# A change to a kernel

A Trainium2 kernel in raw Bass for eight cores. Each change is traced through the code before it is run; then its result is given, and at the end why.

## The inputs

From the reference program:

~~~python
kernel_name = 'mk_conv_seq_d1_conv_nchw512_6cd7ee'
_drawn_inputs = setup_inputs
def setup_inputs(seed: int = 0):
    np.random.seed(seed)
    _w = jnp.asarray
    def _rec_inputs():
        import jax
        import jax.numpy as jnp
        _gk = jax.random.key(seed)
        x = -9.26e-05 + 0.9999 * jax.random.normal(jax.random.fold_in(_gk, 1), (8, 512, 96, 96), jnp.float32)
        return x
    x = _rec_inputs()
    def _L0_conv_setup():
        import jax, jax.numpy as jnp
        import numpy as np
        C = 512
        CQK = C // 8
        key = jax.random.key(seed)
        ks = jax.random.split(key, 8)
        x = jax.random.normal(ks[0], (8, C, 96, 96), dtype=jnp.float32)
        wq = jax.random.normal(ks[1], (CQK, C), dtype=jnp.float32) * 0.02
        bq = jnp.zeros((CQK,), dtype=jnp.float32)
        wk = jax.random.normal(ks[2], (CQK, C), dtype=jnp.float32) * 0.02
        bk = jnp.zeros((CQK,), dtype=jnp.float32)
        wv = jax.random.normal(ks[3], (C, C), dtype=jnp.float32) * 0.02
        bv = jnp.zeros((C,), dtype=jnp.float32)
        gamma = jnp.ones((1,), dtype=jnp.float32) * 0.5
        return {'x': x, 'wq': wq, 'bq': bq, 'wk': wk, 'bk': bk, 'wv': wv, 'bv': bv, 'gamma': gamma}
    _L0_conv_all = _L0_conv_setup()
    _L0_conv_in = {k: v for k, v in _L0_conv_all.items() if k in ('wq', 'bq', 'wk', 'bk', 'wv', 'bv', 'gamma', )}
    del _L0_conv_all
    return {
        "x": x,
        "L0_conv_wq": _L0_conv_in["wq"],
        "L0_conv_bq": _L0_conv_in["bq"],
        "L0_conv_wk": _L0_conv_in["wk"],
        "L0_conv_bk": _L0_conv_in["bk"],
        "L0_conv_wv": _L0_conv_in["wv"],
        "L0_conv_bv": _L0_conv_in["bv"],
        "L0_conv_gamma": _L0_conv_in["gamma"],
    }
def setup_inputs(seed=0):
    import zlib
    import numpy as np
    out = dict(_drawn_inputs(seed))
    spreads = {'L0_conv_bq': (0.0, 0.299), 'L0_conv_bk': (0.0, 0.8), 'L0_conv_bv': (0.0, 0.1)}
    factors = {}
    for name, (base, spread) in spreads.items():
        noise = np.random.default_rng([zlib.crc32(name.encode()), seed]).standard_normal(out[name].shape)
        drawn = base * np.exp(spread * noise) if base else spread * noise
        out[name] = jnp.asarray(drawn.astype(out[name].dtype))
    for name, factor in factors.items():
        out[name] = (out[name] * factor).astype(out[name].dtype)
    return out
~~~

## The kernel

This version passes the check below.

~~~python
from contextlib import ExitStack
import concourse.bass as bass
from concourse import mybir
ALU = mybir.AluOpType
ACT = mybir.ActivationFunctionType
AX_X = mybir.AxisListType.X
F32 = mybir.dt.float32
F32R = mybir.dt.float32r
P = 128
def build(nc, x_cols, x_pix, x_grp, wqk_t, bqk, wv_t, bv, gamma, out):
    C, W, H = x_cols.shape
    CQK = wqk_t.shape[1] // 2
    KT = C // P
    L = H
    PIX = H * W
    LINES = 4
    UP = LINES * L
    COLS = W // LINES
    ROWS = H // LINES
    UNITS = COLS + ROWS
    TURNED = 5
    AHEAD = 5
    EARLY = 3
    FIRST = 2
    BLOCK = 32
    TERMS = 3
    assert H == W and 2 * CQK == P and C % P == 0 and W % LINES == 0 and UP <= 512 and LINES == KT == 4
    x_blocks = x_grp.rearrange("(k p) g w j -> p k (g w j)", p=P)
    x_col_blocks = x_cols.rearrange("(k p) w h -> p k (w h)", p=P)
    out_blocks = out.rearrange("(k p) g w j -> p k (g w j)", p=P)
    wv_tiles = wv_t.rearrange("(k p) c -> p k c", p=P)
    with ExitStack() as ctx:
        def sb(name, shape, dt=F32, stack=ctx):
            return stack.enter_context(nc.sbuf_tensor(name, shape, dt))
        def ps(name):
            return ctx.enter_context(nc.psum_tensor(name, [P, 512], F32))
        def sem(name):
            return ctx.enter_context(nc.semaphore(name))
        with ExitStack() as columns_only:
            wqk_hi = sb("wqk_hi", [P, KT, P], F32R, columns_only)
            wqk_lo = sb("wqk_lo", [P, KT, P], F32R, columns_only)
            x_hi = sb("x_hi", [P, KT, UP], F32R, columns_only)
            x_lo = sb("x_lo", [P, KT, UP], F32R, columns_only)
            arrivals = sb("arrivals", [P, KT * C], F32, columns_only)
            qk_line = sb("qk_line", [P, UP], F32, columns_only)
            probs_turned_odd = sb("probs_turned_odd", [L, LINES, L], F32, columns_only)
            probs_odd = sb("probs_odd", [L, LINES, L], F32, columns_only)
        wv_hi = sb("wv_hi", [P, KT, C], F32R)
        wv_lo = sb("wv_lo", [P, KT, C], F32R)
        y_hi = sb("y_hi", [P, KT, UP], F32R)
        y_lo = sb("y_lo", [P, KT, UP], F32R)
        sb("beyond_columns", [P, KT * C + 3 * UP - 2 * KT * UP])
        x_in = arrivals[:, 0:KT * UP].rearrange("p (k n) -> p k n", k=KT)
        wqk_raw = arrivals[:, KT * UP:KT * (UP + P)].rearrange("p (k c) -> p k c", k=KT)
        wv_raw = arrivals[:, :].rearrange("p (k c) -> p k c", k=KT)
        y = sb("y", [P, KT, PIX])
        qk = sb("qk", [P, PIX])
        x_early = [None] + [y[:, :, t * UP:(t + 1) * UP] for t in range(1, EARLY + 1)]
        k_line = sb("k_line", [P, UP])
        x_turned = sb("x_turned", [L, TURNED, C])
        probs_even = sb("probs_even", [L, LINES, L])
        probs_turned_even = sb("probs_turned_even", [L, LINES, L])
        small = sb("small", [P, 2 + 2 * KT + 3 * LINES])
        bqk_col = small[:, 0:1]
        gamma_col = small[:, 1:2]
        bv_col = small[:, 2:2 + KT]
        bias_col = small[:, 2 + KT:2 + 2 * KT]
        neg_max, row_sum, row_inv = [
            small[0:L, 2 + 2 * KT + LINES * n:2 + 2 * KT + LINES * (n + 1)] for n in range(3)]
        v_ps = [ps("v_ps%d" % m) for m in range(KT)]
        y_ps = [ps("y_ps0"), ps("y_ps1"), ps("y_ps2")]
        score_banks = [ps("score_bank"), v_ps[1]]
        qk_ps = [bank[:, 0:UP] for bank in (v_ps[0], y_ps[2])]
        score_ps = [bank[0:L, 0:UP].rearrange("h (j g) -> h j g", j=LINES) for bank in score_banks]
        place = [u % 2 if u <= COLS + 1 else 0 for u in range(UNITS)]
        scores_of = [score_ps[n] for n in place]
        probs_of = [[probs_even, probs_odd][n] for n in place]
        turned_of = [[probs_turned_even, probs_turned_odd][n] for n in place]
        def unit_before(u):
            return next((n for n in range(u - 1, -1, -1) if place[n] == place[u]), None)
        y_bank = [[y_ps[0], y_ps[1], v_ps[2], v_ps[3]][line % 4] if line < W else y_ps[line % 3]
                  for line in range(W + H)]
        def line_before(line):
            return next((n for n in range(line - 1, -1, -1) if y_bank[n] is y_bank[line]), None)
        def y_tile(line):
            return y_bank[line][:, 0:KT * L].rearrange("p (k g) -> p k g", k=KT)
        def y_by_group(line):
            return y_bank[line][:, 0:KT * L].rearrange("p (k g j) -> p k g j", k=KT, j=LINES)
        wqk_in, small_in = sem("wqk_in"), sem("small_in")
        wv_in = [sem("wv_in%d" % k) for k in range(KT)]
        x_arrived = [sem("x_arrived%d" % k) for k in range(KT)]
        x_early_in = [None] + [[sem("x_early_in%d_%d" % (t, k)) for k in range(KT)] for t in range(1, EARLY + 1)]
        turned_in = [sem("turned_in%d" % n) for n in range(TURNED)]
        rest_in = [sem("rest_in0"), sem("rest_in1")]
        out_stored = sem("out_stored")
        proj_done, scores_done, mix_done = sem("proj_done"), sem("scores_done"), sem("mix_done")
        y_used, v_done = sem("y_used"), sem("v_done")
        wv_hi_done = sem("wv_hi_done")
        x_hi_done, qk_out, exp_done, row_staged, y_hi_done = (
            sem("x_hi_done"), sem("qk_out"), sem("exp_done"), sem("row_staged"), sem("y_hi_done"))
        wqk_hi_done, wqk_lo_done = sem("wqk_hi_done"), sem("wqk_lo_done")
        first_x_lo_done, bias_done = sem("first_x_lo_done"), sem("bias_done")
        pad_zeroed = sem("pad_zeroed")
        max_done, inv_done, probs_done, turn_done = (
            sem("max_done"), sem("inv_done"), sem("probs_done"), sem("turn_done"))
        column_staged, out_done = sem("column_staged"), sem("out_done")
        odd_y_out, y_out = sem("odd_y_out"), sem("y_out")
        def y_taken(line):
            if line < W:
                return (odd_y_out if line % 2 else y_out), line // 2 + 1
            return y_out, W // 2 + line - W + 1
        wv_scaled, wv_lo_done = sem("wv_scaled"), sem("wv_lo_done")
        x_lo_done, y_lo_done = sem("x_lo_done"), sem("y_lo_done")
        def x_split(t, k):
            if t < FIRST:
                return first_x_lo_done, t * KT + k + 1
            return x_lo_done, (t - FIRST) * KT + k + 1
        def x_of(t):
            return x_early[t] if 1 <= t <= EARLY else x_in
        def row_pixels(row, n):
            return slice(row * W, (row + n) * W)
        def group(g):
            return row_pixels(g * LINES, LINES)
        def y_column(line):
            return y[:, :, :].rearrange("p k (g w j) -> p k g w j", w=W, j=LINES)[:, :, :, line, :]
        def y_row(row):
            return y[:, :, group(row // LINES)].rearrange("p k (w j) -> p k w j", j=LINES)[:, :, :, row % LINES]
        def by_columns(t, unit):
            return t.rearrange("p (h w) -> p w h", w=W)[:, unit * LINES:(unit + 1) * LINES, :]
        block = ctx.enter_context(nc.Block())
        @block.sync
        def _(sp):
            def load_x(t, k):
                if t >= 1:
                    before = t - 1 if t > EARLY + 1 else 0
                    sp.wait_ge(*x_split(before, k))
                sp.dma_start(x_in[:, k, :], x_col_blocks[:, k, t * UP:(t + 1) * UP]).then_inc(x_arrived[k], 16)
            def load_early_x(t, k):
                sp.dma_start(x_early[t][:, k, :], x_col_blocks[:, k, t * UP:(t + 1) * UP])\
                  .then_inc(x_early_in[t][k], 16)
            def load_turned(line):
                if line >= TURNED:
                    sp.wait_ge(mix_done, line - TURNED + 1)
                pixels = x_pix[:, line, :] if line < W else x_pix[line - W, :, :]
                sp.dma_start(x_turned[:, line % TURNED, :], pixels).then_inc(turned_in[line % TURNED], 16)
            def load_wv(k):
                sp.wait_ge(*x_split(COLS - 1, KT - 1))
                sp.dma_start(wv_raw[:, k, :], wv_tiles[:, k, :]).then_inc(wv_in[k], 16)
            def load_rest(g):
                sp.wait_ge(y_lo_done, (g + 1) * KT)
                sp.dma_start(y[:, :, group(g)], x_blocks[:, :, group(g)]).then_inc(rest_in[g % 2], 16)
            sp.dma_start(wqk_raw, wqk_t.rearrange("(k p) c -> p k c", p=P)).then_inc(wqk_in, 16)
            for k in range(KT):
                load_x(0, k)
            for k in range(KT - 1):
                load_early_x(1, k)
            sp.dma_start(bqk_col, bqk).then_inc(small_in, 16)
            sp.dma_start(bv_col, bv).then_inc(small_in, 16)
            sp.dma_start(gamma_col, gamma.to_broadcast([P, 1])).then_inc(small_in, 16)
            load_early_x(1, KT - 1)
            for k in range(KT):
                load_early_x(2, k)
            for n in range(LINES):
                load_early_x(3, n)
                load_turned(n)
            load_turned(LINES)
            for k in range(KT):
                load_x(EARLY + 1, k)
            for t in range(COLS):
                for j in range(LINES):
                    load_turned(t * LINES + j + TURNED)
                    if t == 0 and j == LINES - 1:
                        for k in range(KT):
                            load_x(AHEAD, k)
                    elif 1 <= t < COLS - AHEAD:
                        load_x(t + AHEAD, j)
                    if t + AHEAD == COLS + 1:
                        load_wv(j)
            for g in range(-2, ROWS):
                for j in range(LINES):
                    if g >= 0 and j == LINES - 1:
                        for m in range(KT):
                            if m % 2 == 1 or g == ROWS - 1:
                                ms = slice(m, m + 1) if g == ROWS - 1 else slice(m - 1, m + 1)
                                sp.wait_ge(out_done, g * KT + m + 1)
                                sp.dma_start(out_blocks[:, ms, group(g)],
                                             y[:, ms, group(g)]).then_inc(out_stored, 16)
                    line = (COLS + g + 2) * LINES + j + TURNED
                    if line < UNITS * LINES:
                        load_turned(line)
                    if g == 0 and j == 0:
                        load_rest(0)
                if 0 <= g < ROWS - 1:
                    load_rest(g + 1)
            sp.wait_ge(out_stored, 16 * (2 * (ROWS - 1) + KT))
        @block.tensor
        def _(pe):
            def project(t, ks=range(KT)):
                for k in ks:
                    if t >= 2 and k == 0:
                        pe.wait_ge(qk_out, t - 1)
                    for n, (w, xs) in enumerate([(wqk_hi, x_hi), (wqk_lo, x_hi), (wqk_hi, x_lo)]):
                        if t == 0 and k == 0 and n < TERMS - 1:
                            pe.wait_ge([wqk_hi_done, wqk_lo_done][n], 1)
                        if n == 0:
                            pe.wait_ge(x_hi_done, t * KT + k + 1)
                        if n == TERMS - 1:
                            pe.wait_ge(*x_split(t, k))
                        mm = pe.matmul(qk_ps[t % 2], w[:, k, :], xs[:, k, :], start=(k == 0 and n == 0),
                                       stop=(k == KT - 1 and n == TERMS - 1))
                    mm.then_inc(proj_done, 1)
            def scores(u):
                if u == 0:
                    pe.wait_ge(pad_zeroed, 1)
                if unit_before(u) is not None:
                    pe.wait_ge(exp_done, unit_before(u) + 1)
                if u < COLS:
                    pe.wait_ge(column_staged, u + 1)
                else:
                    pe.wait_ge(row_staged, u - COLS + 1)
                for j in range(LINES):
                    line = slice(j * L, (j + 1) * L)
                    q_over_k = qk_line[:, line] if u < COLS else qk[:, row_pixels((u - COLS) * LINES + j, 1)]
                    mm = pe.matmul(scores_of[u][:, j, :], q_over_k, k_line[:, line], start=True, stop=True)
                mm.then_inc(scores_done, 1)
            def mix(u, j):
                line = u * LINES + j
                if j == 0:
                    pe.wait_ge(turn_done, u + 1)
                pe.wait_ge(turned_in[line % TURNED], (line // TURNED + 1) * 16)
                if line_before(line) is not None:
                    pe.wait_ge(*y_taken(line_before(line)))
                for k in range(KT):
                    mm = pe.matmul(y_tile(line)[:, k, :], x_turned[:, line % TURNED, k * P:(k + 1) * P],
                                   turned_of[u][:, j, :], start=True, stop=True)
                mm.then_inc(mix_done, 1)
            def values(g, k, m):
                if g == 0 and k == 0 and m == 0:
                    pe.wait_ge(wv_hi_done, KT)
                    pe.wait_ge(wv_lo_done, KT)
                if k == 0 and g >= 1:
                    pe.wait_ge(out_done, (g - 1) * KT + m + 1)
                for n, (w, ys) in enumerate([(wv_hi, y_hi), (wv_lo, y_hi), (wv_hi, y_lo)]):
                    if m == 0 and n == 0:
                        pe.wait_ge(y_hi_done, g * KT + k + 1)
                    if m == 0 and n == TERMS - 1:
                        pe.wait_ge(y_lo_done, g * KT + k + 1)
                    mm = pe.matmul(v_ps[m][:, 0:UP], w[:, k, m * P:(m + 1) * P], ys[:, k, :],
                                   start=(k == 0 and n == 0), stop=(k == KT - 1 and n == TERMS - 1))
                if k == KT - 1:
                    mm.then_inc(v_done, 1)
                elif m == KT - 1:
                    mm.then_inc(y_used, 1)
            project(0)
            project(1, range(0, 2))
            scores(0)
            project(1, range(2, KT))
            project(2)
            for j in range(LINES):
                mix(0, j)
                if j == 0:
                    scores(1)
                else:
                    project(3, [j - 1])
            scores(2)
            project(3, [KT - 1])
            mix(1, 0)
            project(4, [0])
            mix(1, 1)
            project(4, range(1, KT))
            scores(3)
            mix(1, 2)
            mix(1, 3)
            for t in range(2, COLS):
                scores(t + 2)
                if t + 3 < COLS:
                    project(t + 3)
                for j in range(LINES):
                    mix(t, j)
            scores(COLS + 2)
            for u in range(COLS, COLS + 2):
                for j in range(LINES):
                    mix(u, j)
            for g in range(ROWS - 1):
                u = COLS + g + 2
                for k in range(KT):
                    for m in range(KT):
                        values(g, k, m)
                    if k == 0 and u + 1 < UNITS:
                        scores(u + 1)
                    if k >= 1 and u < UNITS:
                        mix(u, k - 1)
                if u < UNITS:
                    mix(u, LINES - 1)
            for m in range(KT):
                for k in range(KT):
                    values(ROWS - 1, k, m)
        @block.scalar
        def _(act):
            def split_x(t, k):
                if 1 <= t <= EARLY:
                    act.wait_ge(x_early_in[t][k], 16)
                else:
                    act.wait_ge(x_arrived[k], (t - EARLY + 1) * 16 if t > EARLY else 16)
                if t >= 1:
                    act.wait_ge(proj_done, (t - 1) * KT + k + 1)
                act.copy(x_hi[:, k, :], x_of(t)[:, k, :]).then_inc(x_hi_done, 1)
            def take_qk(t):
                act.wait_ge(proj_done, (t + 1) * KT)
                act.activation(by_columns(qk[:, :], t), qk_ps[t % 2].rearrange("p (w h) -> p w h", h=H), ACT.Identity,
                               bias=bqk_col).then_inc(qk_out, 1)
            def take_column(line):
                act.wait_ge(mix_done, line + 1)
                if line == 1:
                    act.wait_ge(*x_split(EARLY, KT - 1))
                act.copy(y_column(line), y_by_group(line)).then_inc(odd_y_out, 1)
            def split_wv(k):
                act.wait_ge(wv_scaled, k + 1)
                act.wait_ge(proj_done, COLS * KT)
                act.copy(wv_hi[:, k, :], wv_raw[:, k, :]).then_inc(wv_hi_done, 1)
            def stage_row(g):
                act.wait_ge(scores_done, COLS + g)
                act.copy(k_line[0:CQK, :], qk[CQK:P, group(g)]).then_inc(row_staged, 1)
            def exps(u):
                act.wait_ge(max_done, u + 1)
                if unit_before(u) is not None:
                    act.wait_ge(turn_done, unit_before(u) + 1)
                for j in range(LINES):
                    e = act.activation(probs_of[u][:, j, :], scores_of[u][:, j, :], ACT.Exp, bias=neg_max[:, j:j + 1],
                                       accum_out=row_sum[:, j:j + 1])
                e.then_inc(exp_done, 1)
                if COLS - 1 <= u < UNITS - 1:
                    stage_row(u + 1 - COLS)
            def split_y(g, k):
                act.wait_ge(*y_taken(W + (g + 1) * LINES - 1))
                if g >= 1 and k < KT - 1:
                    act.wait_ge(y_used, (g - 1) * (KT - 1) + k + 1)
                elif g >= 1:
                    act.wait_ge(v_done, g * KT)
                act.copy(y_hi[:, k, :], y[:, k, group(g)]).then_inc(y_hi_done, 1)
            for t in range(4):
                for k in range(KT):
                    if t == 1 and k == KT - 1:
                        act.wait_ge(small_in, 16 * 3)
                        take_qk(0)
                    split_x(t, k)
                    if t == 2 and k == 1:
                        exps(0)
                if t == 2:
                    take_qk(1)
                if t == 3:
                    take_qk(2)
                    exps(1)
            for t in range(COLS):
                if t >= 1:
                    take_column(t * LINES - 1)
                for k in range(KT):
                    if t + 4 < COLS:
                        split_x(t + 4, k)
                    if t == 0 and k == 1:
                        take_column(1)
                if t + 3 < COLS:
                    take_qk(t + 3)
                exps(t + 2)
                if t >= 1:
                    take_column(t * LINES + 1)
                if t >= COLS - 3:
                    split_wv(t - (COLS - 3))
            take_column(W - 1)
            exps(COLS + 2)
            split_wv(KT - 1)
            act.wait_ge(wv_lo_done, KT)
            for k in range(KT):
                split_y(0, k)
            for g in range(ROWS):
                u = COLS + g + 2
                for k in range(KT):
                    if g + 1 < ROWS:
                        split_y(g + 1, k)
                    if k == 0 and u + 1 < UNITS:
                        exps(u + 1)
        @block.vector
        def _(dve):
            def split_x(t, k):
                dve.wait_ge(x_hi_done, t * KT + k + 1)
                dve.tensor_tensor(x_lo[:, k, :], x_of(t)[:, k, :], x_hi[:, k, :].bitcast(F32), ALU.subtract)\
                    .then_inc(first_x_lo_done, 1)
            def stage_column(t):
                dve.wait_ge(qk_out, t + 1)
                if t >= 1:
                    dve.wait_ge(scores_done, t)
                dve.tensor_copy(qk_line[:, :].rearrange("p (w h) -> p w h", h=H), by_columns(qk[:, :], t))
                dve.tensor_copy(k_line[0:CQK, :].rearrange("p (w h) -> p w h", h=H), by_columns(qk[CQK:P, :], t))\
                   .then_inc(column_staged, 1)
            def row_max(u):
                dve.wait_ge(scores_done, u + 1)
                dve.tensor_reduce(neg_max, scores_of[u], AX_X, ALU.max, negate=True).then_inc(max_done, 1)
            def divide(u):
                dve.wait_ge(exp_done, u + 1)
                dve.reciprocal(row_inv, row_sum).then_inc(inv_done, 1)
                dve.wait_ge(inv_done, u + 1)
                dve.tensor_tensor(probs_of[u][:, :, :], probs_of[u][:, :, :],
                                  row_inv.rearrange("h (j o) -> h j o", o=1).to_broadcast([L, LINES, L]),
                                  ALU.mult).then_inc(probs_done, 1)
            def turn(u):
                if unit_before(u) is not None:
                    dve.wait_ge(mix_done, (unit_before(u) + 1) * LINES)
                dve.wait_ge(probs_done, u + 1)
                for a in range(0, L, BLOCK):
                    for b in range(0, L, BLOCK):
                        d = dve.transpose(turned_of[u][b:b + BLOCK, :, a:a + BLOCK],
                                          probs_of[u][a:a + BLOCK, :, b:b + BLOCK])
                d.then_inc(turn_done, 1)
            def take_column(line):
                dve.wait_ge(mix_done, line + 1)
                if line == 0:
                    dve.wait_ge(*x_split(EARLY, KT - 1))
                dve.tensor_copy(y_column(line), y_by_group(line)).then_inc(y_out, 1)
            def add_row(line):
                if line == W:
                    dve.wait_ge(*y_taken(W - 2))
                    dve.wait_ge(*y_taken(W - 1))
                dve.wait_ge(mix_done, line + 1)
                row = y_row(line - W)
                dve.tensor_tensor(row, y_tile(line), row, ALU.add).then_inc(y_out, 1)
            def take_output(g, m):
                if m == 0:
                    dve.wait_ge(rest_in[g % 2], (g // 2 + 1) * 16)
                dve.wait_ge(v_done, g * KT + m + 1)
                rest = y[:, m, group(g)]
                dve.scalar_tensor_tensor(out=rest, in0=v_ps[m][:, 0:UP], scalar=bias_col[:, m:m + 1], in1=rest,
                                         op0=ALU.add, op1=ALU.add).then_inc(out_done, 1)
            dve.wait_ge(wqk_in, 16)
            dve.tensor_copy(wqk_hi[:, :, :], wqk_raw).then_inc(wqk_hi_done, 1)
            dve.wait_ge(wqk_hi_done, 1)
            dve.tensor_tensor(wqk_lo[:, :, :], wqk_raw, wqk_hi[:, :, :].bitcast(F32), ALU.subtract)\
                .then_inc(wqk_lo_done, 1)
            for t in range(FIRST):
                for k in range(KT):
                    if t == 1 and k == KT - 1:
                        stage_column(0)
                    split_x(t, k)
            row_max(0)
            dve.wait_ge(small_in, 16 * 3)
            dve.tensor_scalar(bias_col, bv_col, gamma_col, 2.0, ALU.mult, ALU.mult).then_inc(bias_done, 1)
            divide(0)
            turn(0)
            stage_column(1)
            row_max(1)
            stage_column(2)
            divide(1)
            for t in range(COLS):
                if t >= 2:
                    take_column(t * LINES - 2)
                    row_max(t + 2)
                turn(t + 1)
                if t == 0:
                    take_column(0)
                if t < 2:
                    row_max(t + 2)
                if t < COLS - 3:
                    stage_column(t + 3)
                take_column(t * LINES if t >= 1 else 2)
                divide(t + 2)
            take_column(W - 2)
            row_max(COLS + 2)
            turn(COLS + 1)
            for j in range(LINES):
                if j == 2:
                    divide(COLS + 2)
                add_row(W + j)
            for j in range(LINES):
                if j == 1:
                    turn(COLS + 2)
                add_row(W + LINES + j)
            dve.wait_ge(bias_done, 1)
            for g in range(ROWS):
                u = COLS + g + 2
                if u + 1 < UNITS:
                    row_max(u + 1)
                    divide(u + 1)
                if u < UNITS:
                    add_row(u * LINES)
                    add_row(u * LINES + 1)
                for m in range(KT):
                    take_output(g, m)
                if u < UNITS:
                    add_row(u * LINES + 2)
                    add_row(u * LINES + 3)
                if u + 1 < UNITS:
                    turn(u + 1)
        @block.gpsimd
        def _(pool):
            def split_x(t, k):
                pool.wait_ge(x_hi_done, t * KT + k + 1)
                pool.tensor_tensor(x_lo[:, k, :], x_of(t)[:, k, :], x_hi[:, k, :].bitcast(F32), ALU.subtract)\
                    .then_inc(x_lo_done, 1)
            def split_y(g, k):
                pool.wait_ge(y_hi_done, g * KT + k + 1)
                if g == 0 and k == 2:
                    pool.wait_ge(mix_done, (COLS + 2) * LINES)
                pool.tensor_tensor(y_lo[:, k, :], y[:, k, group(g)], y_hi[:, k, :].bitcast(F32), ALU.subtract)\
                    .then_inc(y_lo_done, 1)
            pool.memset(k_line[CQK:P, :], 0.0).then_inc(pad_zeroed, 1)
            pool.wait_ge(pad_zeroed, 1)
            for t in range(FIRST, COLS):
                for k in range(KT):
                    split_x(t, k)
            pool.wait_ge(small_in, 16 * 3)
            for k in range(KT):
                pool.wait_ge(wv_in[k], 16)
                pool.tensor_scalar(wv_raw[:, k, :], wv_raw[:, k, :], gamma_col, None, ALU.mult).then_inc(wv_scaled, 1)
            for k in range(KT):
                pool.wait_ge(wv_hi_done, k + 1)
                pool.tensor_tensor(wv_lo[:, k, :], wv_raw[:, k, :], wv_hi[:, k, :].bitcast(F32), ALU.subtract)\
                    .then_inc(wv_lo_done, 1)
            for g in range(ROWS):
                for k in range(KT):
                    split_y(g, k)
def kernel(x, L0_conv_wq, L0_conv_bq, L0_conv_wk, L0_conv_bk, L0_conv_wv, L0_conv_bv, L0_conv_gamma):
    import numpy as np
    import concourse.bacc as bacc
    from concourse.bass_utils import run_bass_kernel_spmd
    x = np.ascontiguousarray(x)
    cores, C = x.shape[0], x.shape[1]
    H, W = x.shape[2], x.shape[3]
    by_group = x.reshape(cores, C, H // 4, 4, W).transpose(0, 1, 2, 4, 3)
    images = [{"x_cols": np.ascontiguousarray(x[b].transpose(0, 2, 1)),
               "x_pix": np.ascontiguousarray(x[b].transpose(1, 2, 0)),
               "x_grp": np.ascontiguousarray(by_group[b])} for b in range(cores)]
    shared = {
        "wqk_t": np.ascontiguousarray(np.concatenate([L0_conv_wq, L0_conv_wk]).T),
        "bqk": np.concatenate([L0_conv_bq, L0_conv_bk]).reshape(P, 1),
        "wv_t": np.ascontiguousarray(np.asarray(L0_conv_wv).T),
        "bv": np.ascontiguousarray(np.asarray(L0_conv_bv).reshape(C // P, P).T),
        "gamma": np.asarray(L0_conv_gamma).reshape(1, 1),
    }
    nc = bacc.Bacc("TRN2", target_bir_lowering=False, num_devices=cores, dynamic_dma_scratch_size=64)
    args = [nc.dram_tensor(n, a.shape, mybir.dt.from_np(a.dtype), kind="ExternalInput").ap()
            for n, a in {**images[0], **shared}.items()]
    out = nc.dram_tensor("out", by_group.shape[1:], F32, kind="ExternalOutput").ap()
    build(nc, *args, out)
    r = run_bass_kernel_spmd(nc, [{**image, **shared} for image in images], core_ids=list(range(cores)))
    outs = np.stack([r.results[b]["out"] for b in range(cores)])
    return np.ascontiguousarray(outs.transpose(0, 1, 2, 4, 3).reshape(x.shape))
~~~

## The check

Each version is built for the chip and then run in the instruction-level simulator with its race detector on. The run must end, and the outputs must be finite and agree with the reference within bounds. A version can fail by a data race, a semaphore race, a deadlock, NaN or inf, wrong values, a read of memory that it has not written, or a refusal by the build. The simulator fills memory that was never written with NaN and refuses most reads of bytes that still belong to an earlier tile.

## Change 1, to the kernel above

~~~diff
--- before.py
+++ after.py
@@ -19,10 +19,13 @@
     ROWS = H // LINES
     UNITS = COLS + ROWS
     TURNED = 5
-    AHEAD = 5
+    AHEAD = 6
     EARLY = 3
     FIRST = 2
     BLOCK = 32
+    HALF = P // 2
+    SLOTS = 6
+    TAIL = 4
     TERMS = 3
     assert H == W and 2 * CQK == P and C % P == 0 and W % LINES == 0 and UP <= 512 and LINES == KT == 4
     x_blocks = x_grp.rearrange("(k p) g w j -> p k (g w j)", p=P)
@@ -42,22 +45,22 @@
             x_hi = sb("x_hi", [P, KT, UP], F32R, columns_only)
             x_lo = sb("x_lo", [P, KT, UP], F32R, columns_only)
             arrivals = sb("arrivals", [P, KT * C], F32, columns_only)
-            qk_line = sb("qk_line", [P, UP], F32, columns_only)
             probs_turned_odd = sb("probs_turned_odd", [L, LINES, L], F32, columns_only)
             probs_odd = sb("probs_odd", [L, LINES, L], F32, columns_only)
+            x_turned_last = sb("x_turned_last", [L, C], F32, columns_only)
         wv_hi = sb("wv_hi", [P, KT, C], F32R)
         wv_lo = sb("wv_lo", [P, KT, C], F32R)
         y_hi = sb("y_hi", [P, KT, UP], F32R)
         y_lo = sb("y_lo", [P, KT, UP], F32R)
-        sb("beyond_columns", [P, KT * C + 3 * UP - 2 * KT * UP])
-        x_in = arrivals[:, 0:KT * UP].rearrange("p (k n) -> p k n", k=KT)
-        wqk_raw = arrivals[:, KT * UP:KT * (UP + P)].rearrange("p (k c) -> p k c", k=KT)
+        sb("beyond_columns", [P, KT * C + 2 * UP + C - 2 * KT * UP])
         wv_raw = arrivals[:, :].rearrange("p (k c) -> p k c", k=KT)
         y = sb("y", [P, KT, PIX])
         qk = sb("qk", [P, PIX])
+        wqk_raw = y[:, 0, (EARLY + 1) * UP:(EARLY + 1) * UP + KT * P].rearrange("p (k c) -> p k c", k=KT)
         x_early = [None] + [y[:, :, t * UP:(t + 1) * UP] for t in range(1, EARLY + 1)]
         k_line = sb("k_line", [P, UP])
-        x_turned = sb("x_turned", [L, TURNED, C])
+        qk_line = sb("qk_line", [P, UP])
+        x_turned = sb("x_turned", [L, TURNED - 1, C])
         probs_even = sb("probs_even", [L, LINES, L])
         probs_turned_even = sb("probs_turned_even", [L, LINES, L])
         small = sb("small", [P, 2 + 2 * KT + 3 * LINES])
@@ -67,6 +70,20 @@
         bias_col = small[:, 2 + KT:2 + 2 * KT]
         neg_max, row_sum, row_inv = [
             small[0:L, 2 + 2 * KT + LINES * n:2 + 2 * KT + LINES * (n + 1)] for n in range(3)]
+        def chunk(t, k):
+            return (t if t == 0 else t - EARLY) * KT + k
+        def chunk_at(n):
+            return (0 if n < KT else n // KT + EARLY), n % KT
+        x_slots = ([arrivals[:, s * UP:(s + 1) * UP] for s in range(SLOTS - 1)] + [qk_line[:, :]]
+                   + [qk[:, (COLS - TAIL + s) * UP:(COLS - TAIL + s + 1) * UP] for s in range(TAIL)])
+        x_slot, chunk_before = [], []
+        filled = [-1] * len(x_slots)
+        for n in range((COLS - EARLY) * KT):
+            free = range(len(x_slots)) if chunk_at(n)[0] <= COLS - TAIL else range(SLOTS)
+            s = min(free, key=lambda s: filled[s])
+            x_slot.append(s)
+            chunk_before.append(filled[s])
+            filled[s] = n
         v_ps = [ps("v_ps%d" % m) for m in range(KT)]
         y_ps = [ps("y_ps0"), ps("y_ps1"), ps("y_ps2")]
         score_banks = [ps("score_bank"), v_ps[1]]
@@ -82,18 +99,27 @@
                   for line in range(W + H)]
         def line_before(line):
             return next((n for n in range(line - 1, -1, -1) if y_bank[n] is y_bank[line]), None)
+        def turned_slot(line):
+            return line % TURNED if line < W + 2 * LINES else line % (TURNED - 1)
+        def turned_line_before(line):
+            return next((n for n in range(line - 1, -1, -1) if turned_slot(n) == turned_slot(line)), None)
+        def turned_fills(line):
+            return sum(turned_slot(n) == turned_slot(line) for n in range(line + 1))
+        def x_turned_of(line):
+            return x_turned_last[:, :] if turned_slot(line) == TURNED - 1 else x_turned[:, turned_slot(line), :]
         def y_tile(line):
             return y_bank[line][:, 0:KT * L].rearrange("p (k g) -> p k g", k=KT)
         def y_by_group(line):
             return y_bank[line][:, 0:KT * L].rearrange("p (k g j) -> p k g j", k=KT, j=LINES)
         wqk_in, small_in = sem("wqk_in"), sem("small_in")
         wv_in = [sem("wv_in%d" % k) for k in range(KT)]
-        x_arrived = [sem("x_arrived%d" % k) for k in range(KT)]
+        x_arrived = [sem("x_arrived%d" % s) for s in range(SLOTS + TAIL)]
         x_early_in = [None] + [[sem("x_early_in%d_%d" % (t, k)) for k in range(KT)] for t in range(1, EARLY + 1)]
         turned_in = [sem("turned_in%d" % n) for n in range(TURNED)]
         rest_in = [sem("rest_in0"), sem("rest_in1")]
         out_stored = sem("out_stored")
-        proj_done, scores_done, mix_done = sem("proj_done"), sem("scores_done"), sem("mix_done")
+        x_hi_used, proj_done = sem("x_hi_used"), sem("proj_done")
+        scores_done, mix_done = sem("scores_done"), sem("mix_done")
         y_used, v_done = sem("y_used"), sem("v_done")
         wv_hi_done = sem("wv_hi_done")
         x_hi_done, qk_out, exp_done, row_staged, y_hi_done = (
@@ -115,34 +141,33 @@
             if t < FIRST:
                 return first_x_lo_done, t * KT + k + 1
             return x_lo_done, (t - FIRST) * KT + k + 1
-        def x_of(t):
-            return x_early[t] if 1 <= t <= EARLY else x_in
-        def row_pixels(row, n):
-            return slice(row * W, (row + n) * W)
+        def x_of(t, k):
+            return x_early[t][:, k, :] if 1 <= t <= EARLY else x_slots[x_slot[chunk(t, k)]]
         def group(g):
-            return row_pixels(g * LINES, LINES)
+            return slice(g * UP, (g + 1) * UP)
         def y_column(line):
             return y[:, :, :].rearrange("p k (g w j) -> p k g w j", w=W, j=LINES)[:, :, :, line, :]
         def y_row(row):
             return y[:, :, group(row // LINES)].rearrange("p k (w j) -> p k w j", j=LINES)[:, :, :, row % LINES]
-        def by_columns(t, unit):
-            return t.rearrange("p (h w) -> p w h", w=W)[:, unit * LINES:(unit + 1) * LINES, :]
+        def by_rows(t, g):
+            return t.rearrange("p (w h) -> p h w", h=H)[:, g * LINES:(g + 1) * LINES, :]
         block = ctx.enter_context(nc.Block())
         @block.sync
         def _(sp):
             def load_x(t, k):
-                if t >= 1:
-                    before = t - 1 if t > EARLY + 1 else 0
-                    sp.wait_ge(*x_split(before, k))
-                sp.dma_start(x_in[:, k, :], x_col_blocks[:, k, t * UP:(t + 1) * UP]).then_inc(x_arrived[k], 16)
+                n = chunk(t, k)
+                if chunk_before[n] >= 0:
+                    sp.wait_ge(*x_split(*chunk_at(chunk_before[n])))
+                sp.dma_start(x_slots[x_slot[n]], x_col_blocks[:, k, t * UP:(t + 1) * UP])\
+                  .then_inc(x_arrived[x_slot[n]], 16)
             def load_early_x(t, k):
                 sp.dma_start(x_early[t][:, k, :], x_col_blocks[:, k, t * UP:(t + 1) * UP])\
                   .then_inc(x_early_in[t][k], 16)
             def load_turned(line):
-                if line >= TURNED:
-                    sp.wait_ge(mix_done, line - TURNED + 1)
+                if turned_line_before(line) is not None:
+                    sp.wait_ge(mix_done, turned_line_before(line) + 1)
                 pixels = x_pix[:, line, :] if line < W else x_pix[line - W, :, :]
-                sp.dma_start(x_turned[:, line % TURNED, :], pixels).then_inc(turned_in[line % TURNED], 16)
+                sp.dma_start(x_turned_of(line), pixels).then_inc(turned_in[turned_slot(line)], 16)
             def load_wv(k):
                 sp.wait_ge(*x_split(COLS - 1, KT - 1))
                 sp.dma_start(wv_raw[:, k, :], wv_tiles[:, k, :]).then_inc(wv_in[k], 16)
@@ -164,17 +189,17 @@
                 load_early_x(3, n)
                 load_turned(n)
             load_turned(LINES)
-            for k in range(KT):
-                load_x(EARLY + 1, k)
+            for t in range(EARLY + 1, AHEAD):
+                for k in range(KT):
+                    load_x(t, k)
             for t in range(COLS):
                 for j in range(LINES):
                     load_turned(t * LINES + j + TURNED)
-                    if t == 0 and j == LINES - 1:
-                        for k in range(KT):
-                            load_x(AHEAD, k)
-                    elif 1 <= t < COLS - AHEAD:
+                    if t + AHEAD < COLS - 2:
                         load_x(t + AHEAD, j)
-                    if t + AHEAD == COLS + 1:
+                    elif COLS - 2 <= t + AHEAD - 1 < COLS:
+                        load_x(t + AHEAD - 1, j)
+                    if t == COLS - 4:
                         load_wv(j)
             for g in range(-2, ROWS):
                 for j in range(LINES):
@@ -195,20 +220,24 @@
             sp.wait_ge(out_stored, 16 * (2 * (ROWS - 1) + KT))
         @block.tensor
         def _(pe):
+            def project_hi(t, k):
+                if t >= 2 and k == 0:
+                    pe.wait_ge(qk_out, t - 1)
+                for n, w in enumerate([wqk_hi, wqk_lo]):
+                    if t == 0 and k == 0:
+                        pe.wait_ge([wqk_hi_done, wqk_lo_done][n], 1)
+                    if n == 0:
+                        pe.wait_ge(x_hi_done, t * KT + k + 1)
+                    mm = pe.matmul(qk_ps[t % 2], w[:, k, :], x_hi[:, k, :], start=(k == 0 and n == 0), stop=False)
+                mm.then_inc(x_hi_used, 1)
+            def project_lo(t, k):
+                pe.wait_ge(*x_split(t, k))
+                pe.matmul(qk_ps[t % 2], wqk_hi[:, k, :], x_lo[:, k, :], start=False, stop=(k == KT - 1))\
+                  .then_inc(proj_done, 1)
             def project(t, ks=range(KT)):
                 for k in ks:
-                    if t >= 2 and k == 0:
-                        pe.wait_ge(qk_out, t - 1)
-                    for n, (w, xs) in enumerate([(wqk_hi, x_hi), (wqk_lo, x_hi), (wqk_hi, x_lo)]):
-                        if t == 0 and k == 0 and n < TERMS - 1:
-                            pe.wait_ge([wqk_hi_done, wqk_lo_done][n], 1)
-                        if n == 0:
-                            pe.wait_ge(x_hi_done, t * KT + k + 1)
-                        if n == TERMS - 1:
-                            pe.wait_ge(*x_split(t, k))
-                        mm = pe.matmul(qk_ps[t % 2], w[:, k, :], xs[:, k, :], start=(k == 0 and n == 0),
-                                       stop=(k == KT - 1 and n == TERMS - 1))
-                    mm.then_inc(proj_done, 1)
+                    project_hi(t, k)
+                    project_lo(t, k)
             def scores(u):
                 if u == 0:
                     pe.wait_ge(pad_zeroed, 1)
@@ -220,19 +249,21 @@
                     pe.wait_ge(row_staged, u - COLS + 1)
                 for j in range(LINES):
                     line = slice(j * L, (j + 1) * L)
-                    q_over_k = qk_line[:, line] if u < COLS else qk[:, row_pixels((u - COLS) * LINES + j, 1)]
+                    q_over_k = qk[:, (u * LINES + j) * L:(u * LINES + j + 1) * L] if u < COLS else qk_line[:, line]
                     mm = pe.matmul(scores_of[u][:, j, :], q_over_k, k_line[:, line], start=True, stop=True)
                 mm.then_inc(scores_done, 1)
             def mix(u, j):
                 line = u * LINES + j
                 if j == 0:
                     pe.wait_ge(turn_done, u + 1)
-                pe.wait_ge(turned_in[line % TURNED], (line // TURNED + 1) * 16)
+                pe.wait_ge(turned_in[turned_slot(line)], turned_fills(line) * 16)
                 if line_before(line) is not None:
                     pe.wait_ge(*y_taken(line_before(line)))
                 for k in range(KT):
-                    mm = pe.matmul(y_tile(line)[:, k, :], x_turned[:, line % TURNED, k * P:(k + 1) * P],
-                                   turned_of[u][:, j, :], start=True, stop=True)
+                    for low in range(0, P, HALF):
+                        mm = pe.matmul(y_tile(line)[low:low + HALF, k, :],
+                                       x_turned_of(line)[:, k * P + low:k * P + low + HALF],
+                                       turned_of[u][:, j, :], start=True, stop=True)
                 mm.then_inc(mix_done, 1)
             def values(g, k, m):
                 if g == 0 and k == 0 and m == 0:
@@ -274,7 +305,10 @@
             for t in range(2, COLS):
                 scores(t + 2)
                 if t + 3 < COLS:
-                    project(t + 3)
+                    for k in range(KT):
+                        project_hi(t + 3, k)
+                    for k in range(KT):
+                        project_lo(t + 3, k)
                 for j in range(LINES):
                     mix(t, j)
             scores(COLS + 2)
@@ -288,10 +322,9 @@
                         values(g, k, m)
                     if k == 0 and u + 1 < UNITS:
                         scores(u + 1)
-                    if k >= 1 and u < UNITS:
-                        mix(u, k - 1)
-                if u < UNITS:
-                    mix(u, LINES - 1)
+                    if k == 2 and u < UNITS:
+                        for j in range(LINES):
+                            mix(u, j)
             for m in range(KT):
                 for k in range(KT):
                     values(ROWS - 1, k, m)
@@ -301,14 +334,14 @@
                 if 1 <= t <= EARLY:
                     act.wait_ge(x_early_in[t][k], 16)
                 else:
-                    act.wait_ge(x_arrived[k], (t - EARLY + 1) * 16 if t > EARLY else 16)
+                    n = chunk(t, k)
+                    act.wait_ge(x_arrived[x_slot[n]], x_slot[:n + 1].count(x_slot[n]) * 16)
                 if t >= 1:
-                    act.wait_ge(proj_done, (t - 1) * KT + k + 1)
-                act.copy(x_hi[:, k, :], x_of(t)[:, k, :]).then_inc(x_hi_done, 1)
+                    act.wait_ge(x_hi_used, (t - 1) * KT + k + 1)
+                act.copy(x_hi[:, k, :], x_of(t, k)).then_inc(x_hi_done, 1)
             def take_qk(t):
                 act.wait_ge(proj_done, (t + 1) * KT)
-                act.activation(by_columns(qk[:, :], t), qk_ps[t % 2].rearrange("p (w h) -> p w h", h=H), ACT.Identity,
-                               bias=bqk_col).then_inc(qk_out, 1)
+                act.activation(qk[:, t * UP:(t + 1) * UP], qk_ps[t % 2], ACT.Identity, bias=bqk_col).then_inc(qk_out, 1)
             def take_column(line):
                 act.wait_ge(mix_done, line + 1)
                 if line == 1:
@@ -320,7 +353,11 @@
                 act.copy(wv_hi[:, k, :], wv_raw[:, k, :]).then_inc(wv_hi_done, 1)
             def stage_row(g):
                 act.wait_ge(scores_done, COLS + g)
-                act.copy(k_line[0:CQK, :], qk[CQK:P, group(g)]).then_inc(row_staged, 1)
+                if g == 0:
+                    act.wait_ge(*x_split(COLS - 1, KT - 1))
+                act.copy(qk_line[:, :].rearrange("p (j w) -> p j w", w=W), by_rows(qk[:, :], g))
+                act.copy(k_line[0:CQK, :].rearrange("p (j w) -> p j w", w=W), by_rows(qk[CQK:P, :], g))\
+                   .then_inc(row_staged, 1)
             def exps(u):
                 act.wait_ge(max_done, u + 1)
                 if unit_before(u) is not None:
@@ -352,18 +389,24 @@
                     take_qk(2)
                     exps(1)
             for t in range(COLS):
-                if t >= 1:
+                if t == 0:
+                    for k in range(KT):
+                        split_x(t + 4, k)
+                        if k == 1:
+                            take_column(1)
+                    take_qk(t + 3)
+                    exps(t + 2)
+                else:
                     take_column(t * LINES - 1)
-                for k in range(KT):
+                    exps(t + 2)
+                    if t + 3 < COLS:
+                        take_qk(t + 3)
                     if t + 4 < COLS:
-                        split_x(t + 4, k)
-                    if t == 0 and k == 1:
-                        take_column(1)
-                if t + 3 < COLS:
-                    take_qk(t + 3)
-                exps(t + 2)
-                if t >= 1:
+                        split_x(t + 4, 0)
                     take_column(t * LINES + 1)
+                    for k in range(1, KT):
+                        if t + 4 < COLS:
+                            split_x(t + 4, k)
                 if t >= COLS - 3:
                     split_wv(t - (COLS - 3))
             take_column(W - 1)
@@ -383,15 +426,15 @@
         def _(dve):
             def split_x(t, k):
                 dve.wait_ge(x_hi_done, t * KT + k + 1)
-                dve.tensor_tensor(x_lo[:, k, :], x_of(t)[:, k, :], x_hi[:, k, :].bitcast(F32), ALU.subtract)\
+                if t >= 1:
+                    dve.wait_ge(proj_done, (t - 1) * KT + k + 1)
+                dve.tensor_tensor(x_lo[:, k, :], x_of(t, k), x_hi[:, k, :].bitcast(F32), ALU.subtract)\
                     .then_inc(first_x_lo_done, 1)
             def stage_column(t):
                 dve.wait_ge(qk_out, t + 1)
                 if t >= 1:
                     dve.wait_ge(scores_done, t)
-                dve.tensor_copy(qk_line[:, :].rearrange("p (w h) -> p w h", h=H), by_columns(qk[:, :], t))
-                dve.tensor_copy(k_line[0:CQK, :].rearrange("p (w h) -> p w h", h=H), by_columns(qk[CQK:P, :], t))\
-                   .then_inc(column_staged, 1)
+                dve.tensor_copy(k_line[0:CQK, :], qk[CQK:P, t * UP:(t + 1) * UP]).then_inc(column_staged, 1)
             def row_max(u):
                 dve.wait_ge(scores_done, u + 1)
                 dve.tensor_reduce(neg_max, scores_of[u], AX_X, ALU.max, negate=True).then_inc(max_done, 1)
@@ -458,9 +501,11 @@
                     take_column(0)
                 if t < 2:
                     row_max(t + 2)
-                if t < COLS - 3:
+                if t < 2:
                     stage_column(t + 3)
                 take_column(t * LINES if t >= 1 else 2)
+                if 2 <= t < COLS - 3:
+                    stage_column(t + 3)
                 divide(t + 2)
             take_column(W - 2)
             row_max(COLS + 2)
@@ -480,24 +525,22 @@
                     row_max(u + 1)
                     divide(u + 1)
                 if u < UNITS:
-                    add_row(u * LINES)
-                    add_row(u * LINES + 1)
+                    for j in range(LINES):
+                        add_row(u * LINES + j)
                 for m in range(KT):
                     take_output(g, m)
-                if u < UNITS:
-                    add_row(u * LINES + 2)
-                    add_row(u * LINES + 3)
                 if u + 1 < UNITS:
                     turn(u + 1)
         @block.gpsimd
         def _(pool):
             def split_x(t, k):
                 pool.wait_ge(x_hi_done, t * KT + k + 1)
-                pool.tensor_tensor(x_lo[:, k, :], x_of(t)[:, k, :], x_hi[:, k, :].bitcast(F32), ALU.subtract)\
+                pool.wait_ge(proj_done, (t - 1) * KT + k + 1)
+                pool.tensor_tensor(x_lo[:, k, :], x_of(t, k), x_hi[:, k, :].bitcast(F32), ALU.subtract)\
                     .then_inc(x_lo_done, 1)
             def split_y(g, k):
                 pool.wait_ge(y_hi_done, g * KT + k + 1)
-                if g == 0 and k == 2:
+                if g == 0 and k == 1:
                     pool.wait_ge(mix_done, (COLS + 2) * LINES)
                 pool.tensor_tensor(y_lo[:, k, :], y[:, k, group(g)], y_hi[:, k, :].bitcast(F32), ALU.subtract)\
                     .then_inc(y_lo_done, 1)
~~~

### Trace

1. Hunks in order.
 - Constants: AHEAD becomes 6; HALF, SLOTS and TAIL are added.
 - Buffers: `qk_line` moves out of the overlay, `x_turned_last` moves in, `beyond_columns` grows, `wqk_raw` moves into `y`, and `x_turned` has four slots.
 - x slots: ten slots (five in `arrivals`, `qk_line`, four in the tail of `qk`), with `chunk_before`.
 - Turned helpers: modulo 5 below line 104, modulo 4 from there.
 - Semaphores: `x_arrived` is per slot; `x_hi_used` is new.
 - `qk` layout: column order, with `by_rows`.
 - SP: new load schedule.
 - PE: `project` splits into `project_hi` and `project_lo`; `mix` writes 64-partition halves; mixes of the tail are grouped.
 - ACT: `split_x` waits on `x_hi_used`; `take_qk` is contiguous; `stage_row` makes two copies; the loop is reordered.
 - DVE: `split_x` waits on `proj_done`; `stage_column` makes one copy; `stage_column` and `add_row` move.
 - Pool: `split_x` gains a `proj_done` wait; the `split_y` guard moves to k == 1.

2. Overlay in words per partition. Column side: `wqk_hi` 0–512, `wqk_lo` –1024, `x_hi` –2560, `x_lo` –4096, `arrivals` –6144, `probs_turned_odd` –6528, `probs_odd` –6912, `x_turned_last` –7424. Second side: 2048+2048+1536+1536 = 7168, plus `beyond_columns` 2048+768+512-3072 = 256, giving 7424. The two sides match.

3. Does `y_lo` overwrite live bytes? `y_lo` starts at 5632. k=0 ends at 6016, inside `arrivals`; k=1 ends at 6400 and enters `probs_turned_odd`; k=3 enters `x_turned_last`. `if g == 0 and k == 1: pool.wait_ge(mix_done, (COLS + 2) * LINES)` waits for 104 mixes. The last odd-place unit is 25 (lines 100–103), and the last line in slot 4 is 99. Both are done by then. The k=0 write follows `y_hi_done`, which ACT produces after `act.wait_ge(wv_lo_done, KT)`.

4. `wqk_raw` occupies words 1536–2048 of plane 0 of `y`; early x occupies 384–1536, so they are disjoint. The first write of y columns waits for `mix_done`. PE reaches a mix only after `project(0)` waited for `wqk_lo_done`, so the DVE reads are finished.

5. x slots. For n = 0..71 the slot is n % 10; at n = 72 (t = 21) only slots 0–5 are allowed, whose oldest entries are slots 2 (62), 3, 4, 5, then 0 (70) and 1 (71). n = 10 waits for chunk (0,0); n = 12 waits for (0,2). A slot is refilled only after `x_split` of its predecessor, which itself came after arrival, so no two fills of one `x_arrived` semaphore are in flight together. The `qk` tail slots serve t ≤ 20; `take_qk(20)` waits for `proj_done` 84, and PE's lo matmuls waited for those splits. `qk_line` as slot 5 is protected by `act.wait_ge(*x_split(COLS - 1, KT - 1))` in `stage_row(0)`.

6. Could SP hang? At loop t, `load_x(t+6, 3)` waits for the split of (t+4, 1). That needs `project_lo(t+3, 1)` and ACT's `split_x(t+4, 1)`, which follows `take_column(4t+1)`. Lines through 4t+8 have already been requested. Loads 22 and 23 fall at t = 17 and 18, ahead of their projections at t = 19 and 20. In the tail, line 108 waits for `mix_done` 105, and mix 104 needs only lines loaded earlier. No cycle appears.

7. Layout of `qk`. Scores for u < 24 read column lines directly; rows 64–127 of `k_line` are zero. `by_rows` views w*H+h as [p, h, w], and the row copies produce [p, j, w]. The values are consistent.

8. Now `x_hi`. It has two kinds of reader: PE's two hi matmuls, and the DVE or Pool subtract `x_of(t, k), x_hi[:, k, :].bitcast(F32), ALU.subtract`. Before the change ACT overwrote it after `act.wait_ge(proj_done, (t - 1) * KT + k + 1)`. PE increments `proj_done` only after waiting for `x_split`, so that count covered the subtract too. Now the wait is `act.wait_ge(x_hi_used, (t - 1) * KT + k + 1)`, incremented by `mm.then_inc(x_hi_used, 1)` in `project_hi`, before `project_lo` waits for the split. Does something else cover the subtract?

9. Middle trip, ACT loop t = 5. `take_qk(8)` waits for `proj_done` 36, so all of `project_lo(8)` is done and therefore every subtract of t = 8. `split_x(9, 0..3)` follows it on ACT. For t ≥ 1 in that loop the earlier `take_qk` closes the gap.

10. First trip, `split_x(1, 0)`. ACT has issued `split_x(0, 0..3)`; `take_qk(0)` comes only at t == 1, k == 3. The waits are `x_early_in[1][0]` ≥ 16, whose DMA waits for nothing, and `x_hi_used` ≥ 1. The latter comes from the hi matmuls of (0,0), needing `wqk_hi_done`, `wqk_lo_done` and `x_hi_done` 1. The DVE subtract of (0,0) starts on `x_hi_done` 1 after finishing `wqk_lo`, so it and those two matmuls begin at about the same moment. No wait orders its read of `x_hi[:, 0, :]` before ACT's `act.copy(x_hi[:, 0, :], ...)`. `x_hi_used` ≥ 2 would imply `project_lo(0,0)` and hence the subtract, but ACT asks for 1.

11. The gap repeats for (1,1), (1,2), for (2,k) ahead of `take_qk(1)`, for (3,k) ahead of `take_qk(2)`, and for (4,k) at t = 0 ahead of `take_qk(3)`, the last ones against Pool subtracts. The new `proj_done` waits in the DVE and Pool `split_x` protect only `x_lo`. The Trainium skill describes engines as independent processors meeting only through semaphores, so no hidden order exists.

12. Remaining places. `mix` writes partitions 0–63 and 64–127 from stationary slices of 64 columns: different quadrants and legal starts. `turned_fills` counts per slot; line 104 takes slot 0 after line 100, line 107 slot 3 after 103. `stage_row` increments after the second copy on ACT's FIFO queue. DVE performs `add_row` 104–107 before `take_output(0, ·)`, while PE's k=3 values follow mix 107; that mix needs only `add_row(104)`.

13. Forecast: the unordered pair, DVE's read of `x_hi[:, 0, :]` for column unit 0 and ACT's rewrite for unit 1, is met near the start and nothing closes it. The race detector should report it before any wrong value is compared.

Verdict before the run: it fails with a data race (chance of passing: 9 in 100).

### Result

The version failed with a data race.

~~~text
RaceCondition: Single-core race (core 0)
WRITE(x_hi) without proper synchronization with prior op READ(x_hi) which is DVE instruction #3, but this WRITE is only synchronized with DVE instructions through #2.
Prior Instruction I-6051 : DVE TensorTensor wait:S[x_hi_done]>=1 out=[dt.float32r@x_lo_set:[[1536, 128], [1, 384]]] in=[dt.float32@arrivals_set:[[2048, 128], [1, 384]], dt.float32@x_hi_set:[[1536, 128], [1, 384]]] op=AluOpType.subtract  update:S[first_x_lo_done]++1
Current Instruction I-4968 : ACT TensorCopy wait:S[x_hi_used]>=1 out=[dt.float32r@x_hi_set:[[1536, 128], [1, 384]]] in=[dt.float32@y_set+384:[[36864, 128], [1, 384]]]  update:S[x_hi_done]++1
~~~

## Trying a fix

Steps 10 and 11 found this. The prior op is the DVE subtract after `x_hi_done` 1, with `arrivals` slot 0 as input; the current op is ACT's copy of early x (`y_set+384`) after `x_hi_used` 1. ACT's rewrite must also wait for `x_split(t - 1, k)`, which covers the DVE and Pool readers of every trip.

~~~diff
--- before.py
+++ after.py
@@ -339,4 +339,5 @@
                 if t >= 1:
                     act.wait_ge(x_hi_used, (t - 1) * KT + k + 1)
+                    act.wait_ge(*x_split(t - 1, k))
                 act.copy(x_hi[:, k, :], x_of(t, k)).then_inc(x_hi_done, 1)
             def take_qk(t):
~~~

Both kinds of reader of `x_hi[:, k, :]` now finish before ACT rewrites it, while `project_lo` stays off that path. Deadlock is the new risk. The subtract of (t - 1, k) needs its own `x_hi` copy and `project_lo(t - 2, k)`; for (1, 3) DVE also needs `take_qk(0)`, which ACT issues earlier. None needs the waiting copy. The overlay, slot and tail orders recount cleanly, but a hidden second fault there remains possible. Chance of passing: 87 in 100.

The patched version passed the check.

The pass confirms that the added wait closes the reported pair and brings no deadlock in the simulator; the patched version was not run on a chip. It cures the fault and gives up only the unsafe overlap of ACT's copy with a subtract. "`project_lo` stays off that path" is too wide. At (1, 3) and from unit 5 on, `take_qk(t - 1)` stands ahead of the copy on ACT and already waits for all of unit t - 1's `project_lo`, so there the added wait orders nothing new. For the other copies, only `project_lo(t - 1, k)` is off the path: from t = 2 on, the subtract of (t - 1, k) itself waits for `project_lo(t - 2, k)`.

## Why change 1 failed

The deciding rule is that a rewrite must be ordered after every reader; it comes from the message and the Trainium skill's architecture page, which calls unsynchronized concurrent access to one memory a real hazard. Before the change, `proj_done` covered the subtract only because PE had waited for `x_split`. On a chip, a subtract that meets unit 1's `x_hi` would give a wrong `x_lo` (not run).

The trace in hindsight. The forecast was right. Steps 8 and 10 decided it, naming the very pair in the message.

Step 11 is false in extent. "for (2,k) ahead of `take_qk(1)`": only (2,0) and (2,1) are open, because `exps(0)` comes after `split_x(2, 1)` and waits for `row_max(0)`, which DVE issues after all its subtracts of units 0 and 1. "for (4,k) at t = 0": only (4,0) and (4,1) are open, because `take_column(1)` follows k == 1 and waits for `x_split(EARLY, KT - 1)`. Pairs (1,1), (1,2) and (3,k) stand as listed, though the run stopped at the first (not run).

Step 6 is false at t = 0 where it says that `split_x(t+4, 1)` "follows `take_column(4t+1)`": there `split_x(4, 1)` comes just before `take_column(1)`. It waits for less, so the finding of no cycle stands. The pass of the patched version, which differs by one wait, agrees with the slot, load-order and overlay checks.

To carry over. When a wait on a late count is replaced by one on an earlier count so that a buffer frees sooner, list every reader of that buffer on every engine and check which of them the late count covered only through another engine's wait.
